# A change to a kernel

A Trainium2 kernel in raw Bass. Each change is traced through the code before it is run; then its result is given, and at the end why.

## The inputs

From the reference program:

~~~python
kernel_name = 'mk_macaron_d1_jaxref_r4_77af8a'
~~~

The reference program's inputs, by name, type and shape:

~~~text
L0_attn_hidden_states: float32 [8, 512, 256]
L0_attn_Wq: float32 [256, 256]
L0_attn_bq: float32 [256]
L0_attn_Wk: float32 [256, 256]
L0_attn_bk: float32 [256]
L0_attn_Wv: float32 [256, 256]
L0_attn_bv: float32 [256]
L0_attn_Wo: float32 [256, 256]
L0_attn_bo: float32 [256]
L0_attn_pos_bias: float32 [16, 128, 128]
L0_ffn_macro_w: float32 [256, 4]
L0_ffn_micro_w: float32 [4, 256, 2]
L0_ffn_gate_w: float32 [8, 256, 512]
L0_ffn_up_w: float32 [8, 256, 512]
L0_ffn_down_w: float32 [8, 512, 256]
~~~

## The kernel

This version passes the check below. Parts that the changes do not touch are left out, as marked.

~~~python
import concourse.bass as bass
from concourse import mybir
from contextlib import ExitStack
F32 = mybir.dt.float32
I32 = mybir.dt.int32
F16 = mybir.dt.float16
ALU = mybir.AluOpType
ACT = mybir.ActivationFunctionType
AX = mybir.AxisListType
P = 128
B, S, D = 8, 512, 256
T = B * S
NT = T // P
TB = S // P
DC = D // P
F = 512
FC = F // P
G, E = 4, 2
NEXP = G * E
NS = NT + G - 1
NR = G + NEXP
C_W, C_MEAN, C_RSTD, C_TOK, RW = D, D + 2, D + 3, D + 4, D + 5
CAP = T + P
SPARE = G * CAP
H, HD = 16, 16
W, STRIDE = 128, 64
NWIN = (S - W) // STRIDE + 1
HQ = 4
NQ = H // HQ
UNITS = NWIN * NQ
HS = 2 * HD
NB = 4
HC = P // HD
LN_EPS = 1e-5
TOPK_EPS = 1e-9
BIG = 3.0e38
CH = DC * F
NGU = 2 * NEXP
NMAT = NGU + NEXP
AHEAD = 2
X_SCALE = 2.0 ** 11
W_SCALE = 2.0 ** 14
H_SCALE = 2.0 ** 15 / (X_SCALE * W_SCALE * (2 * D) ** 2)
WMIN = 1e-12
EXPONENT = 0x7F800000
SCALE_STEPS = 7
LOOK = (4, 5)
SPLIT = (6, 7)
OPEN = 1
NORM_STEPS, ROUTE_STEPS, TABLE_STEPS = 3, 21, 18
CONSTS = 6 + 2 * G + 3 + 3
V_BANK = (6, 6, 7, 6)
NPROJ = 2 * DC + TB
ATTN_LOADS = 9
SHIFTS = 2
def macaron_kernel(nc, x_in, Wq, bq, Wk, bk, Wv, bv, Wo, bo, pos_bias, macro_w, micro_w, gate_w, up_w, down_w, out):
    ctx = ExitStack()
    with ctx:
        def sb(name, shape, dt=F32):
            return ctx.enter_context(nc.sbuf_tensor(name, shape, dt))
        def sem(name):
            return ctx.enter_context(nc.semaphore(name))
        sorted_rows = nc.dram_tensor("sorted_rows", [SPARE + P, RW], F32, kind="Internal").ap()
        saved = nc.dram_tensor("saved", [NGU, P, 2 * CH], F16, kind="Internal").ap()
        mid = nc.dram_tensor("mid", [T + (G + 1) * P, D], F32, kind="Internal").ap()
        w_all = sb("w_all", [P, (NMAT + AHEAD) * CH])
        w16 = w_all[:, :].bitcast(F16)
        gu16 = w16[:, 0:NGU * 2 * CH].rearrange("p (e w h c f) -> p e w h c f", e=NEXP, w=2, h=2, c=DC)
        d16 = w16[:, NGU * 2 * CH:NMAT * 2 * CH].rearrange("p (e h c n) -> p e h c n", e=NEXP, h=2, c=FC)
        def w32(k):
            return w_all[:, (k + AHEAD) * CH:(k + AHEAD + 1) * CH]
        def w_part(k, h):
            return w16[:, (2 * k + h) * CH:(2 * k + h + 1) * CH]
        big = sb("big", [P, NS * RW])
        tiles = big[:, :].rearrange("p (t r) -> p t r", r=RW)
# ... lines 76 to 91 left out
        def rows_in(r, v):
            return v[:, bass.ds(r * TB, TB), :] if type(r) is not int else v[:, r * TB:(r + 1) * TB, :]
# ... lines 94 to 122 left out
        xt = sb("xt", [P, 2, DC, P], F16)
        sl = sb("sl", [P, E, F])
        hb = sb("hb", [P, E, F])
        ht = sb("ht", [P, E, 2, F], F16)
        ew = sb("ew", [P, E])
# ... lines 128 to 133 left out
        back = sb("back", [P, 3])
        yt = sb("yt", [P, D])
        yidx = sb("yidx", [P, 1], I32)
        at = [0]
        def part(*shape):
            n = 1
            for k in shape:
                n *= k
            v = w_all[:, at[0]:at[0] + n]
            at[0] += n
            names = "abcd"[:len(shape)]
            if len(shape) > 1:
                v = v.rearrange(f"p ({' '.join(names)}) -> p {' '.join(names)}",
                                **{c: k for c, k in zip(names, shape)})
            return v
# ... lines 149 to 169 left out
        bank = [ctx.enter_context(nc.psum_tensor(f"bank{i}", [P, 512], F32)) for i in range(8)]
# ... lines 171 to 182 left out
        xt_high, xt_ready, ew_ready = sem("xt_high"), sem("xt_ready"), sem("ew_ready")
        wmax_found, wmax_turned, wmax_diag, wmax_spread = (sem("wmax_found"), sem("wmax_turned"), sem("wmax_diag"),
                                                           sem("wmax_spread"))
        scale_step, scales_ready, w_high, w_low, w_saved = (sem("scale_step"), sem("scales_ready"), sem("w_high"),
                                                            sem("w_low"), sem("w_saved"))
        gu_done, silu_done, h_ready = sem("gu_done"), sem("silu_done"), sem("h_ready")
        ht_psum, ht_high, ht_ready = sem("ht_psum"), sem("ht_high"), sem("ht_ready")
        d_done, y_ready, y_scattered, y_free = sem("d_done"), sem("y_ready"), sem("y_scattered"), sem("y_free")
        aw_loaded, apads_made, nbias_ready, qb_ready, icount_made = (
            sem("aw_loaded"), sem("apads_made"), sem("nbias_ready"), sem("qb_ready"), sem("icount_made"))
        xb_loaded, res_loaded = sem("xb_loaded"), sem("res_loaded")
        proj_done, k_ready, q_ready, v_ready = sem("proj_done"), sem("k_ready"), sem("q_ready"), sem("v_ready")
        km_loaded = [sem("km_loaded0"), sem("km_loaded1")]
        s_done, sb_ready, p_ready = sem("s_done"), sem("sb_ready"), sem("p_ready")
# ... lines 197 to 201 left out
        ctx_zero, acc_done, o_done, res_ready = sem("ctx_zero"), sem("acc_done"), sem("o_done"), sem("res_ready")
        batch_open, unit_open, scatter_open = sem("batch_open"), sem("unit_open"), sem("scatter_open")
        def prep_use(b):
            return b * 2 + (B - 2) if type(b) is not int or b > 1 else B + b
        def route_use(b):
            return b * 2 + (B + 3) if type(b) is not int or b < B - 2 else 2 * B + b
        def flat(v):
            return v.rearrange("p a d -> p (a d)")
        SIDE = {0: ("stats0",),
# ... lines 211 to 234 left out
        SIDE_LAST = {5: ("o0",), 6: ("o1", "add0"), 7: ("o2", "add1"), 8: ("o3", "add2"), 9: ("add3",), 10: ("r_stats0",),
# ... lines 236 to 238 left out
        PREP = ("stats0", "stats1", "norm0", "norm1", "turn_prep", "copy_prep", "k0", "k1", "copy_k0",
                "copy_k1", "q0", "q1", "copy_q0", "copy_q1", "v0", "v1", "v2", "v3",
                "copy_v0", "copy_v1", "copy_v2", "copy_v3")
        def steps(u, first_, last):
            return [s for s in (SIDE_LAST if last else SIDE).get(u, ()) if not (last if s in PREP else first_)]
        def ahead(b, u, last):
            if u + 2 < UNITS:
                return b, u + 2
            return None if last else (b + 1, u + 2 - UNITS)
        def two_by_two(eng, batch):
            batch(0, 0, True, False)
            with eng.Fori(1, B // 2) as i:
                batch(i * 2 - 1, 1, False, False)
                batch(i * 2, 0, False, False)
            batch(B - 1, 1, False, True)
        def which(k):
            return 2 if k >= NGU else k % 2
        def beside(r):
            of = LOOK if r in LOOK else SPLIT
            n = NMAT // len(of)
            k = of.index(r) * n
            return range(k, k + n // 3), range(k + n // 3, k + n)
        block = ctx.enter_context(nc.Block())
        @block.sync
        def _(sp):
            for s in km_loaded:
                sp.sem_inc(s, OPEN)
            def load_x(r, par):
                sp.dma_start(rows_in(r, tiles)[:, :, 0:D], x_in[bass.ds(r, 1)].rearrange("a (t p) d -> p (a t) d", p=P)
                             if type(r) is not int else x_in[r].rearrange("(t p) d -> p t d", p=P)).then_inc(x_loaded[par], 16)
            load_x(0, 0)
            load_x(1, 1)
# ... lines 271 to 285 left out
            def ffn(n):
                t0 = n * NS
                sp.wait_ge(tables_ready, n + 1)
                sp.wait_ge(spare_written, 32)
                sp.wait_ge(scattered[n], 16 * TB * B)
                sp.wait_ge(pads_scattered, 16 * G * (n + 1))
                def load(j):
                    at_ = tile_start[0:1, bass.ds(j, 1)] if type(j) is not int else tile_start[0:1, j:j + 1]
                    row = sp.value_load(at_, min_val=0, max_val=SPARE)
                    dst = tiles[:, j, :] if type(j) is int else flat(tiles[:, bass.ds(j, 1), :])
                    sp.dma_start(dst, sorted_rows[bass.ds(row, P), :]).then_inc(xs_loaded, 16)
                def load_after(j):
                    sp.wait_ge(xs_loaded, (j + t0) * 16)
                    load(j)
                load(0)
                if n == 0:
                    sp.wait_ge(w_low, NMAT)
                    with sp.Fori(1, NGU + 1) as j:
                        load_after(j)
                        k = j - 1
                        sp.dma_start(saved[bass.ds(k, 1)].rearrange("a p n -> p (a n)"),
                                     w16[:, bass.ds(k * (2 * CH), 2 * CH)]).then_inc(w_saved, 16)
                with sp.Fori(1 if n else NGU + 1, NS) as j:
                    load_after(j)
            ffn(0)
            sp.wait_ge(d_done, NS)
            sp.wait_ge(w_saved, 16 * NGU)
            sp.dma_start(wq_s, Wq.rearrange("(c p) n -> p c n", p=P)).then_inc(aw_loaded, 16)
            sp.dma_start(wk_s, Wk.rearrange("(c p) n -> p c n", p=P)).then_inc(aw_loaded, 16)
            sp.dma_start(wv_s, Wv.rearrange("(c p) n -> p c n", p=P)).then_inc(aw_loaded, 16)
            sp.dma_start(nbias, pos_bias.rearrange("h q k -> q h k")).then_inc(aw_loaded, 16)
            sp.dma_start(bv_s, bv.partition_broadcast(P)).then_inc(aw_loaded, 16)
            sp.dma_start(qkb[:, 0, :], bq.rearrange("(c p) -> p c", p=P), allow_slow_non_contiguous=True).then_inc(aw_loaded, 16)
            sp.dma_start(qkb[:, 1, :], bk.rearrange("(c p) -> p c", p=P), allow_slow_non_contiguous=True).then_inc(aw_loaded, 16)
            sp.dma_start(wo_s, Wo.rearrange("(c p) n -> p c n", p=P)).then_inc(aw_loaded, 16)
            sp.dma_start(bo_s, bo.partition_broadcast(P)).then_inc(aw_loaded, 16)
            def rows_of(b):
                if type(b) is int:
                    return mid[b * S:(b + 1) * S, :].rearrange("(t p) d -> p t d", p=P)
                return mid[bass.ds(b * S, S), :].rearrange("(t p) d -> p t d", p=P)
            def load_batch(b):
                sp.dma_start(xb, rows_of(b)).then_inc(xb_loaded, 16)
            def mask_keys(b, half):
                cols = slice(half * S // 2, (half + 1) * S // 2)
                km2 = km.rearrange("p (c h) s -> p c h s", c=DC)
                for h in range(HC):
                    r = HD * h
                    sp.dma_start(km2[r:r + HD, :, h, cols], kt[r:r + HD, :, cols]).then_inc(km_loaded[half], 16)
            def shift_values(b, par):
                sp.wait_ge(v_ready, b * TB + TB)
                v = va[par]
                sp.dma_start(v[0:STRIDE, 1:NWIN:2], v[STRIDE:W, 0:NWIN - 1:2]).then_inc(va_shifted, 16)
                sp.dma_start(v[STRIDE:W, 1:NWIN:2], v[0:STRIDE, 2:NWIN:2]).then_inc(va_shifted, 16)
            def batch(b, par, first_, last):
# ... lines 340 to 342 left out
                if not last:
# ... lines 344 to 350 left out
                    mask_keys(b + 1, 1)
            sp.wait_ge(y_scattered, 16 * NS)
            load_batch(0)
            sp.wait_ge(k_ready, DC)
# ... lines 355 to 390 left out
            def power(k, src, dst):
                pool.wait_ge(var_ready, k + 1)
                pool.tensor_tensor(dst, src, mhalf[:], ALU.pow).then_inc(rstd_ready, 1)
            def scatter(r, k, rows, place_no, counted):
                pool.wait_ge(rstd_ready, k + 1)
                pool.wait_ge(pos_ready, r + 1)
                pool.sem_inc(scatter_open, 1)
                for t in range(TB):
                    pool.indirect_dma_start(sorted_rows, bass.IndirectOffsetOnAxis(ap=pos[:, place_no, t:t + 1], axis=0),
                                            rows[:, t, :], None).then_inc(counted, 16)
            def scatter_pads(n):
                pool.wait_ge(tables_ready, n + 1)
                for g in range(G):
                    pool.indirect_dma_start(sorted_rows, bass.IndirectOffsetOnAxis(ap=pad_pos[:, g:g + 1], axis=0),
                                            pads[:, g, :], None).then_inc(pads_scattered, 16)
            def ffn(n, dst):
                def put(j):
                    pool.wait_ge(y_ready, j + (n * NS + 1) + OPEN)
                    pool.sem_inc(scatter_open, 1)
                    pool.indirect_dma_start(dst, bass.IndirectOffsetOnAxis(ap=yidx[:, 0:1], axis=0),
                                            yt[:], None).then_inc(y_scattered, 16)
                    pool.wait_ge(y_scattered, (j + (n * NS + 1)) * 16)
                    pool.sem_inc(y_free, 1)
                with pool.Fori(0, NS) as j:
                    put(j)
# ... lines 416 to 439 left out
            def accumulate(b, par, n):
                pool.wait_ge(ct_ready, b * NWIN + (n + 1))
                pool.wait_ge(acc_done if n else ctx_zero, b * NWIN + n if n else b + 1)
                win = ctxt[par][:, :, n * STRIDE:n * STRIDE + W]
                pool.tensor_tensor(win, win, ct[:, (par + n) % 2], ALU.add).then_inc(acc_done, 1)
            def bias_residual(b):
                pool.wait_ge(res_loaded, (b + 1) * 16)
                pool.tensor_tensor(stage[:, :, 0:D], stage[:, :, 0:D],
                                   bo_s.unsqueeze(1).to_broadcast([P, TB, D]), ALU.add).then_inc(res_biased, 1)
# ... lines 449 to 475 left out
        def _(act):
            def high(k):
                if k >= AHEAD:
                    act.wait_ge(w_low, k - AHEAD + 1)
                i = which(k)
                nc.scalar.activation(w_part(k, 0), w32(k), ACT.Copy, scale=w_scale[:, i:i + 1]).then_inc(w_high, 1)
            def copy_xnt(k, dst=xnt):
                for c in range(DC):
                    act.wait_ge(xnt_psum, k * DC + (c + 1 + OPEN))
                    nc.scalar.copy(dst[:, c, :], bank[6 + c][:]).then_inc(xnt_ready, 1)
            def exp_logits(r, lg):
                act.wait_ge(logits_done, r + 1)
                nc.scalar.activation(ex[:], lg[:, 0:TB * NR].rearrange("p (t r) -> p t r", r=NR),
                                     ACT.Exp, scale=-1.0).then_inc(ex_ready, 1)
            def ffn(n):
                t0 = n * NS
                def silu(j, e, first_=False):
                    act.wait_ge(gu_done, j * E + (t0 * E + e + 1))
                    if not first_:
                        act.wait_ge(h_ready, j * E + (t0 * E + e - 1))
                    nc.scalar.activation(sl[:, e], bank[2 * e][:], ACT.Silu, scale=back[:, 0:1]).then_inc(silu_done, 1)
                def high_xt(j):
                    act.wait_ge(xt_psum, j + (t0 + 1) + OPEN)
                    nc.scalar.activation(xt[:, 0], bank[7][:, 0:D].rearrange("p (c t) -> p c t", c=DC), ACT.Copy,
                                         scale=X_SCALE).then_inc(xt_high, 1)
                def high_ht(j, e):
                    act.wait_ge(ht_psum, j * E + (t0 * E + e + 1))
                    nc.scalar.copy(ht[:, e, 0], bank[4 + e][:]).then_inc(ht_high, 1)
                nc.scalar.preload_act_table(ACT.Silu)
                high_xt(0)
                silu(0, 0, True)
                high_xt(1)
                silu(0, 1, True)
                high_ht(0, 0)
                with act.Fori(1, NS - 1) as j:
                    silu(j, 0)
                    high_ht(j - 1, 1)
                    high_xt(j + 1)
                    silu(j, 1)
                    high_ht(j, 0)
                j = NS - 1
                silu(j, 0)
                high_ht(j - 1, 1)
                silu(j, 1)
                high_ht(j, 0)
                high_ht(j, 1)
            nc.scalar.preload_act_table(ACT.Exp)
            copy_xnt(0)
            with act.Fori(0, SPLIT[0]) as r:
                exp_logits(r, bank[2])
                copy_xnt(r + 1)
            act.wait_ge(scales_ready, 1)
            for r in SPLIT:
                now, later = beside(r)
# ... lines 530 to 537 left out
            nc.scalar.preload_act_table(ACT.Exp)
            act.wait_ge(aw_loaded, 16 * ATTN_LOADS)
            nc.scalar.mul(qkb[:, 2, :], qkb[:, 0, :], -1.0 / HD ** 0.5).then_inc(qb_ready, 1)
            act.wait_ge(qb_ready, 1)
            def copy_k(b, m):
                act.wait_ge(proj_done, b * NPROJ + (m + 1))
                if m == 0:
                    act.wait_ge(km_loaded[1], b * (16 * HC) + OPEN)
                nc.scalar.activation(kt[:, m, :], bank[6 + m][:], ACT.Identity, bias=qkb[:, 1, m:m + 1]).then_inc(k_ready, 1)
            def copy_q(b, par, m):
                act.wait_ge(proj_done, b * NPROJ + (DC + m + 1))
                nc.scalar.activation(qt[par][:, m, :], bank[6 + m][:], ACT.Identity, bias=qkb[:, 2, m:m + 1],
                                     scale=-1.0 / HD ** 0.5).then_inc(q_ready, 1)
            def copy_values(b, par, n):
                act.wait_ge(pv_done, b * UNITS + (n + 1) * NQ)
                if n or type(b) is not int or b:
                    act.wait_ge(ct_ready, b * NWIN + n)
                nc.scalar.copy(vsum, bank[4 + (par + n) % 2][:, 0:DC * W]).then_inc(vsum_ready, 1)
            def batch(b, par, first_, last):
                for u in range(UNITS):
# ... lines 558 to 593 left out
        def _(pe):
            for s in (xnt_psum, xt_psum, s_done, o_done):
                pe.sem_inc(s, OPEN)
            def transpose(dst, src):
                return nc.tensor.transpose(dst, src, ident[:])
            def turn_batch(k):
                pe.wait_ge(xa_ready, k * TB + TB)
                for c in range(DC):
                    for t in range(TB):
                        tr = transpose(bank[6 + c][:, t * P:(t + 1) * P], xa[:, t, c * P:(c + 1) * P])
                    tr.then_inc(xnt_psum, 1)
            def logits(r, k, lg, src=xnt):
                pe.wait_ge(xnt_ready, k * DC + DC)
                for t in range(TB):
                    for c in range(DC):
                        mm = nc.tensor.matmul(lg[:, t * NR:(t + 1) * NR], src[:, c, t * P:(t + 1) * P], wr[:, c, :],
                                              start=(c == 0), stop=(c == DC - 1))
                mm.then_inc(logits_done, 1)
            def rank(r, rk):
                pe.wait_ge(oh_ready, r + 1)
                nc.tensor.matmul(rk[:, 0:TB * G], tri[:], oh[:].rearrange("p t g -> p (t g)"), start=True, stop=False)
                nc.tensor.matmul(rk[:, 0:TB * G], ones[:], seen[:, 0:TB].rearrange("p t g -> p (t g)"),
                                 start=False, stop=True).then_inc(rank_done, 1)
            def ffn(n, tot):
                t0 = n * NS
                nc.tensor.matmul(tot[:, 0:G], ones[:], seen[:, TB], start=True, stop=True).then_inc(totals_done, 1)
                def tx(j):
                    pe.wait_ge(xn_ready, j + (t0 + 1))
                    pe.wait_ge(xt_ready, j + t0)
                    for c in range(DC):
                        tr = transpose(bank[7][:, c * P:(c + 1) * P], xn[:, c * P:(c + 1) * P])
                    tr.then_inc(xt_psum, 1)
                def parts(chunks):
                    return [(hl, hr, c) for hl, hr in ((0, 0), (0, 1), (1, 0)) for c in range(chunks)]
                def gate_up(j, g, e, first_=False):
                    pe.wait_ge(xt_ready, j + (t0 + 1))
                    if not first_:
                        pe.wait_ge(h_ready, j * E + (t0 * E + e - 1))
                    for w in range(2):
                        for i, (hx, hw, c) in enumerate(parts(DC)):
                            mm = nc.tensor.matmul(bank[2 * e + w][:], xt[:, hx, c, :],
                                                  flat(gu16[:, bass.ds(g * E + e, 1), w, hw, c, :]),
                                                  start=(i == 0), stop=(i == 3 * DC - 1))
                    mm.then_inc(gu_done, 1)
                def th(j, e):
                    pe.wait_ge(h_ready, j * E + (t0 * E + e + 1))
                    pe.wait_ge(ht_ready, j * E + (t0 * E + e - 1) + OPEN)
                    for f in range(FC):
                        tr = transpose(bank[4 + e][:, f * P:(f + 1) * P], hb[:, e, f * P:(f + 1) * P])
                    tr.then_inc(ht_psum, 1)
                def down(j, g, e):
                    pe.wait_ge(ht_ready, j * E + (t0 * E + e + 1) + OPEN)
                    if e == 0:
                        pe.wait_ge(y_ready, j + t0 + OPEN)
                    for i, (hh, hw, f) in enumerate(parts(FC)):
                        mm = nc.tensor.matmul(bank[6][:, 0:D], ht[:, e, hh, f * P:(f + 1) * P],
                                              flat(d16[:, bass.ds(g * E + e, 1), hw, f, :]),
                                              start=(e == 0 and i == 0), stop=(e == E - 1 and i == 3 * FC - 1))
                    if e == E - 1:
                        mm.then_inc(d_done, 1)
                def group(j):
                    at_ = tile_group[0:1, j:j + 1] if type(j) is int else tile_group[0:1, bass.ds(j, 1)]
                    return pe.value_load(at_, min_val=0, max_val=G - 1)
                pe.wait_ge(tables_ready, n + 1)
                pe.wait_ge(w_low, NMAT)
                if n:
                    pe.wait_ge(w_reloaded, 16 * G)
                tx(0)
                g0 = group(0)
                gate_up(0, g0, 0, first_=True)
                gate_up(0, g0, 1, first_=True)
                tx(1)
                th(0, 0)
                with pe.Fori(1, NS - 1) as j:
                    ga = group(j)
                    gb = group(j - 1)
                    gate_up(j, ga, 0)
                    th(j - 1, 1)
                    down(j - 1, gb, 0)
                    gate_up(j, ga, 1)
                    tx(j + 1)
                    th(j, 0)
                    down(j - 1, gb, 1)
                j = NS - 1
                ga, gb = group(j), group(j - 1)
                gate_up(j, ga, 0)
                th(j - 1, 1)
                down(j - 1, gb, 0)
                gate_up(j, ga, 1)
                th(j, 0)
                down(j - 1, gb, 1)
                th(j, 1)
                down(j, ga, 0)
                down(j, ga, 1)
            pe.wait_ge(const_made, CONSTS)
            pe.wait_ge(wr_loaded, 16 * (1 + G))
            turn_batch(0)
            with pe.Fori(0, SPLIT[0]) as r:
# ... lines 692 to 694 left out
            pe.wait_ge(wmax_found, 1)
            nc.tensor.transpose(bank[4][0:3, 0:P], wm[:], ident[:]).then_inc(wmax_turned, 1)
            pe.wait_ge(wmax_diag, 1)
            nc.tensor.matmul(bank[5][:, 0:3], ones[0:3, :], wmt[:, 1:4], start=True, stop=True).then_inc(wmax_spread, 1)
            with pe.Fori(SPLIT[0], B - 1) as r:
                logits(r, r, bank[2])
# ... lines 701 to 707 left out
            def project(m, w):
                for c in range(DC):
                    mm = nc.tensor.matmul(bank[6 + m][:], w[:, c, m * P:(m + 1) * P], xnt[:, c, :],
                                          start=(c == 0), stop=(c == DC - 1))
                mm.then_inc(proj_done, 1)
            def project_v(b, t, ranked):
                if t in (0, 2):
                    pe.wait_ge(q_ready, b * DC + (t // 2 + 1))
                else:
                    pe.wait_ge(v_ready, b * TB + (1 if t == 1 else 2))
                if t == 2 and ranked is not None:
                    pe.wait_ge(pos_ready, ranked)
                for c in range(DC):
                    mm = nc.tensor.matmul(bank[V_BANK[t]][:, 0:D], xnt[:, c, t * P:(t + 1) * P], wv_s[:, c, :],
                                          start=(c == 0), stop=(c == DC - 1))
                mm.then_inc(proj_done, 1)
            def project_out(b, par, t, ready=None):
                if t == 0:
                    pe.wait_ge(acc_done, (b + 1) * NWIN)
                if ready:
                    pe.wait_ge(*ready)
                if t >= 2:
                    pe.wait_ge(res_ready, b * TB + (t - 1) + OPEN)
                for c in range(DC):
                    mm = nc.tensor.matmul(bank[6 + t % 2][:, 0:D], ctxt[par][:, c, t * P:(t + 1) * P], wo_s[:, c, :],
                                          start=(c == 0), stop=(c == DC - 1))
                mm.then_inc(o_done, 1)
# ... lines 735 to 747 left out
            def turn(b, u, early):
                pe.wait_ge(p_ready, b * UNITS + (u + 1))
                if not early:
                    pe.wait_ge(pt_ready, b * UNITS + (u - 1))
                for h in range(HQ):
                    tr = transpose(bank[2 + u % 2][:, h * W:(h + 1) * W], prob[:, u % NB, h])
                tr.then_inc(pt_psum, 1)
# ... lines 755 to 769 left out
            def factors(b, par, n):
                pe.wait_ge(rexp_ready, b * NWIN + (n + 1))
                pe.wait_ge(vsum_ready, b * NWIN + (n + 1))
                for m in range(DC):
                    mm = nc.tensor.matmul(bank[4 + (par + n) % 2][:, (DC + m) * W:(DC + m + 1) * W],
                                          rexp[:, m * HC:(m + 1) * HC, :].rearrange("p h i -> p (h i)"), ident[:],
                                          start=True, stop=True)
                mm.then_inc(rb_done, 1)
            def batch(b, par, first_, last):
                for u in range(UNITS):
# ... lines 780 to 792 left out
                    for s in steps(u, first_, last):
# ... lines 794 to 814 left out
                        if s == "turn_route":
                            pe.wait_ge(res_ready, b * TB + OPEN)
                            if not last:
                                pe.wait_ge(k_ready, b * DC + 2 * DC)
# ... lines 819 to 840 left out
            for t in range(TB):
                project_out(B - 1, 1, t, (xnt_ready, route_use(B - 2) * DC + DC) if t < 2 else None)
            pe.wait_ge(res_ready, B * TB + OPEN)
            turn_batch(route_use(B - 1))
            logits(2 * B - 1, route_use(B - 1), bank[7], xnt_r)
            rank(2 * B - 1, bank[6])
            ffn(1, bank[7])
        @block.vector
        def _(dve):
            for s in (ht_ready, y_ready, res_ready):
                dve.sem_inc(s, OPEN)
            class Chain:
                def __init__(self, name, start):
                    self.name, self.start, self.n = name, start, 0
                def __call__(self, ins):
                    self.n += 1
                    ins.then_inc(self.name, 1)
                    dve.wait_ge(self.name, self.start + self.n)
            def bc(v, axis, shape):
                return v.unsqueeze(axis).to_broadcast(shape)
            def whole(parts):
                said = None
                for said in parts:
                    pass
                return said
            def norm_stats(k, src, mean):
# ... lines 867 to 879 left out
                assert step.n == NORM_STEPS
                nc.vector.tensor_tensor(var, v, dd, ALU.add).then_inc(var_ready, 1)
            def normalise(k, src, mean, rstd, half=None):
                dve.wait_ge(rstd_ready, k + 1)
                dve.wait_ge(xnt_psum, k * DC + OPEN)
                for t in range(TB) if half is None else range(half * TB // 2, (half + 1) * TB // 2):
                    nc.vector.tensor_scalar(xa[:, t, :], src[:, t, 0:D], mean[:, t:t + 1], rstd[:, t:t + 1],
                                            ALU.subtract, ALU.mult).then_inc(xa_ready, 1)
            def stats_route(k, st, st_i, tile0):
                tok = token_no[:, bass.ds(tile0, TB)] if type(tile0) is not int else token_no[:, tile0:tile0 + TB]
                nc.vector.tensor_copy(st_i[:, :, C_TOK], tok)
                yield from norm_stats(k, st, st[:, :, C_MEAN])
            def norm_route(k, st, half=None):
                normalise(k, st, st[:, :, C_MEAN], st[:, :, C_RSTD], half)
# ... lines 894 to 923 left out
            def find_place(r, place_no, rk, step):
                dve.wait_ge(rank_done, r + 1)
                step(nc.vector.tensor_tensor(place[:], rk[:, 0:TB * G].rearrange("p (t g) -> p t g", g=G),
                                             bc(gcap[:], 1, [P, TB, G]), ALU.add))
                step(nc.vector.tensor_tensor(place[:], place[:], oh[:], ALU.mult))
                step(nc.vector.tensor_reduce(posf[:], place[:], AX.X, ALU.add))
                assert step.n == ROUTE_STEPS - 1, step.n
                dst = pos[:, place_no] if type(place_no) is int else flat(pos[:, bass.ds(place_no, 1)])
                step(nc.vector.tensor_copy(dst, posf[:]))
                dve.sem_inc(pos_ready, 1)
# ... lines 934 to 965 left out
            def ffn(n):
                t0 = n * NS
                def of_tile(v, j, lo, hi):
                    if type(j) is int:
                        return v[:, j, lo:hi]
                    return flat(v[:, bass.ds(j, 1), lo:hi])
                def norm_tile(j):
                    dve.wait_ge(xs_loaded, (j + (t0 + 1)) * 16)
                    dve.wait_ge(xt_psum, j + t0 + OPEN)
                    nc.vector.tensor_scalar(xn[:], of_tile(tiles, j, 0, D), of_tile(tiles, j, C_MEAN, C_MEAN + 1),
                                            of_tile(tiles, j, C_RSTD, C_RSTD + 1), ALU.subtract, ALU.mult).then_inc(xn_ready, 1)
                def product(j, e, first_=False):
                    dve.wait_ge(silu_done, j * E + (t0 * E + e + 1))
                    if not first_:
                        dve.wait_ge(ht_psum, j * E + (t0 * E + e - 1))
                    if e == 0:
                        dve.wait_ge(ew_ready, j + (t0 + 1))
                    nc.vector.scalar_tensor_tensor(out=hb[:, e], in0=bank[2 * e + 1][:], scalar=ew[:, e:e + 1],
                                                   in1=sl[:, e], op0=ALU.mult, op1=ALU.mult).then_inc(h_ready, 1)
                def expert_weights(j, first_=False):
                    if not first_:
                        dve.wait_ge(h_ready, j * E + t0 * E)
                    nc.vector.tensor_scalar(ew[:], of_tile(tiles, j, C_W, C_W + E), back[:, 1:2], None,
                                            ALU.mult).then_inc(ew_ready, 1)
                def low_xt(j):
                    dve.wait_ge(xt_high, j + (t0 + 1))
                    nc.vector.scalar_tensor_tensor(out=xt[:, 1], in0=bank[7][:, 0:D].rearrange("p (c t) -> p c t", c=DC),
                                                   scalar=X_SCALE, in1=xt[:, 0], op0=ALU.mult,
                                                   op1=ALU.subtract).then_inc(xt_ready, 1)
                def low_ht(j, e):
                    dve.wait_ge(ht_high, j * E + (t0 * E + e + 1))
                    nc.vector.tensor_tensor(ht[:, e, 1], bank[4 + e][:], ht[:, e, 0], ALU.subtract).then_inc(ht_ready, 1)
                def finish(j):
                    dve.wait_ge(d_done, j + (t0 + 1))
                    dve.wait_ge(y_free, j + t0 + OPEN)
                    nc.vector.tensor_copy(yidx[:], of_tile(tiles_i, j, C_TOK, C_TOK + 1))
                    nc.vector.scalar_tensor_tensor(out=yt[:], in0=bank[6][:, 0:D], scalar=back[:, 2:3], in1=of_tile(tiles, j, 0, D),
                                                   op0=ALU.mult, op1=ALU.add).then_inc(y_ready, 1)
                norm_tile(0)
                expert_weights(0, first_=True)
                low_xt(0)
                norm_tile(1)
                product(0, 0, first_=True)
                low_xt(1)
                product(0, 1, first_=True)
                low_ht(0, 0)
                expert_weights(1)
                with dve.Fori(1, NS - 1) as j:
                    product(j, 0)
                    low_ht(j - 1, 1)
                    norm_tile(j + 1)
                    low_xt(j + 1)
                    product(j, 1)
                    low_ht(j, 0)
                    expert_weights(j + 1)
                    finish(j - 1)
                j = NS - 1
                product(j, 0)
                low_ht(j - 1, 1)
                product(j, 1)
                low_ht(j, 0)
                finish(j - 1)
                low_ht(j, 1)
                finish(j)
            dve.wait_ge(const_made, CONSTS)
            dve.wait_ge(x_loaded[0], 16)
            whole(stats_route(0, rows_in(0, tiles), rows_in(0, tiles_i), 0))
            norm_route(0, rows_in(0, tiles))
            def largest(k):
                nc.vector.tensor_reduce(wmax[:, k:k + 1], w32(k), AX.X, ALU.max, apply_absolute_value=True)
            def scales():
# ... lines 1037 to 1040 left out
                step(nc.vector.tensor_reduce(wmt[:, 0:1], bank[4][0:3, 0:P], AX.X, ALU.max))
                nc.vector.tensor_scalar(wmt[:, 1:4], ident[0:3, 0:3], wmt[:, 0:1], None, ALU.mult).then_inc(wmax_diag, 1)
                dve.wait_ge(wmax_spread, 1)
                step(nc.vector.tensor_scalar(wm[:], bank[5][:, 0:3], WMIN, None, ALU.max))
# ... lines 1045 to 1054 left out
            def low(k):
                dve.wait_ge(w_high, k + 1)
                i = which(k)
                nc.vector.scalar_tensor_tensor(out=w_part(k, 1), in0=w32(k), scalar=w_scale[:, i:i + 1],
                                               in1=w_part(k, 0), op0=ALU.mult, op1=ALU.subtract).then_inc(w_low, 1)
            def route(r, x_count, between=None):
                now, later = beside(r) if between else ((), ())
# ... lines 1062 to 1076 left out
            def came(r):
                return x_loaded[r % 2], 16 * (r // 2 + 1)
# ... lines 1079 to 1096 left out
            def copy_v(b, par, t):
                def pairs(v):
                    return v.rearrange("p (a e i) -> p a e i", e=2, i=HD)
                dve.wait_ge(proj_done, b * NPROJ + (2 * DC + t + 1))
                dst = va[par][:, 2 * t].rearrange("p (a b) (f i) -> p a (b f) i", b=2, i=HD)[:, :, 0:4:3, :]
                nc.vector.tensor_tensor(dst, pairs(bank[V_BANK[t]][:, 0:D]), pairs(bv_s), ALU.add).then_inc(v_ready, 1)
            def biased(b, u, early=False):
                dve.wait_ge(s_done, b * UNITS + (u + 1) + OPEN)
                if not early:
                    dve.wait_ge(p_ready, b * UNITS + (u - NB + 1))
                dve.sem_inc(unit_open, 1)
                for h in range(HQ):
                    i = nc.vector.tensor_tensor_reduce(out=sbias[:, u % NB, h], in0=bank[u % 2][:, h * W:(h + 1) * W],
                                                       in1=nbias[:, (u % NQ) * HQ + h], scale=1.0, scalar=BIG,
                                                       op0=ALU.add, op1=ALU.min, accum_out=nmax[:, u % NB, h:h + 1])
                i.then_inc(sb_ready, 1)
            def copy_pt(b, u, early):
                dve.wait_ge(pt_psum, b * UNITS + (u + 1))
                if not early:
                    dve.wait_ge(pv_done, b * UNITS + (u - 1))
                nc.vector.tensor_copy(pt_s[:, u % 2], bank[2 + u % 2][:]).then_inc(pt_ready, 1)
            def inverse(b, par, n, early=False):
                dve.wait_ge(p_ready, b * UNITS + (n + 1) * NQ)
                nc.vector.reciprocal(rinv, rsum[:, (par + n) % 2]).then_inc(rinv_ready, 1)
                dve.wait_ge(rinv_ready, b * NWIN + (n + 1))
                if not early:
                    dve.wait_ge(rb_done, b * NWIN + n)
                nc.vector.tensor_scalar(rexp[:], bc(rinv, 2, [P, H, HD]), inv_count[:, n:n + 1], None,
                                        ALU.mult).then_inc(rexp_ready, 1)
            def weigh(b, par, n, early=False):
                dve.wait_ge(rb_done, b * NWIN + (n + 1))
                dve.wait_ge(vsum_ready, b * NWIN + (n + 1))
                if not early:
                    dve.wait_ge(acc_done, b * NWIN + (n - 1))
                nc.vector.tensor_tensor(ct[:, (par + n) % 2], bank[4 + (par + n) % 2][:, DC * W:2 * DC * W].rearrange("p (c k) -> p c k", c=DC),
                                        vsum.rearrange("p (c k) -> p c k", c=DC), ALU.mult).then_inc(ct_ready, 1)
            def add_residual(b, t):
                dve.wait_ge(res_biased, b + 1)
                dve.wait_ge(o_done, b * TB + (t + 1) + OPEN)
                nc.vector.tensor_tensor(stage[:, t, 0:D], bank[6 + t % 2][:, 0:D], stage[:, t, 0:D],
                                        ALU.add).then_inc(res_ready, 1)
# ... lines 1138 to 1198 left out
_INS = ['L0_attn_hidden_states', 'L0_attn_Wq', 'L0_attn_bq', 'L0_attn_Wk', 'L0_attn_bk', 'L0_attn_Wv', 'L0_attn_bv',
        'L0_attn_Wo', 'L0_attn_bo', 'L0_attn_pos_bias', 'L0_ffn_macro_w', 'L0_ffn_micro_w', 'L0_ffn_gate_w',
        'L0_ffn_up_w', 'L0_ffn_down_w']
def kernel(**inputs):
# ... lines 1203 to 1208 left out
    for name in _INS:
        a = _np.ascontiguousarray(inputs[name])
        arrays[f"in_{name}"] = a
        args.append(nc.dram_tensor(f"in_{name}", a.shape, _mybir.dt.from_np(a.dtype), kind="ExternalInput").ap())
    args.append(nc.dram_tensor("out_0", (T + (G + 1) * P, D), F32, kind="ExternalOutput").ap())
# ... lines 1214 to 1217 left out
~~~

## The check

Each version is built for the chip and then run in the instruction-level simulator with its race detector on. The run must end, and the outputs must be finite and agree with the reference within bounds. A version can fail by a data race, a semaphore race, a deadlock, NaN or inf, wrong values, a read of memory that it has not written, or a refusal by the build. The simulator fills memory that was never written with NaN and refuses most reads of bytes that still belong to an earlier tile. The race detector takes semaphore waits and drains, with what follows from them, as order. Queue order serves between TensorE's matmuls and transposes, except in the row-tile case below; on another engine it does not order a compute instruction's write after an earlier compute instruction's read, whatever the distance. It also counts as data races, when nothing orders them, two engines on one PSUM bank and 32-partition quadrant, reads included; two matmuls from different row tiles of one tiling mode into one bank and quadrant; and two Pool instructions in which different Q7 cores both read or both write the same 16 partitions, the cores being counted from each operand's start partition. A wait on an engine's compute instruction covers its earlier compute instructions. Most reads of SBUF or PSUM bytes last written under another tensor's name are refused, padding included.

## Change 1, to the kernel above

~~~diff
--- before.py
+++ after.py
@@ -186,8 +186,9 @@
         scale_step, scales_ready, w_high, w_low, w_saved = (sem("scale_step"), sem("scales_ready"), sem("w_high"),
                                                             sem("w_low"), sem("w_saved"))
         gu_done, silu_done, h_ready = sem("gu_done"), sem("silu_done"), sem("h_ready")
-        ht_psum, ht_high, ht_ready = sem("ht_psum"), sem("ht_high"), sem("ht_ready")
-        d_done, y_ready, y_scattered, y_free = sem("d_done"), sem("y_ready"), sem("y_scattered"), sem("y_free")
+        ht_high, ht_ready = sem("ht_high"), sem("ht_ready")
+        e_done, y_half, y_ready, y_scattered, y_free = (sem("e_done"), sem("y_half"), sem("y_ready"), sem("y_scattered"),
+                                                        sem("y_free"))
         aw_loaded, apads_made, nbias_ready, qb_ready, icount_made = (
             sem("aw_loaded"), sem("apads_made"), sem("nbias_ready"), sem("qb_ready"), sem("icount_made"))
         xb_loaded, res_loaded = sem("xb_loaded"), sem("res_loaded")
@@ -308,7 +309,7 @@
                 with sp.Fori(1 if n else NGU + 1, NS) as j:
                     load_after(j)
             ffn(0)
-            sp.wait_ge(d_done, NS)
+            sp.wait_ge(e_done, NS * E)
             sp.wait_ge(w_saved, 16 * NGU)
             sp.dma_start(wq_s, Wq.rearrange("(c p) n -> p c n", p=P)).then_inc(aw_loaded, 16)
             sp.dma_start(wk_s, Wk.rearrange("(c p) n -> p c n", p=P)).then_inc(aw_loaded, 16)
@@ -498,15 +499,17 @@
                     act.wait_ge(xt_psum, j + (t0 + 1) + OPEN)
                     nc.scalar.activation(xt[:, 0], bank[7][:, 0:D].rearrange("p (c t) -> p c t", c=DC), ACT.Copy,
                                          scale=X_SCALE).then_inc(xt_high, 1)
-                def high_ht(j, e):
-                    act.wait_ge(ht_psum, j * E + (t0 * E + e + 1))
-                    nc.scalar.copy(ht[:, e, 0], bank[4 + e][:]).then_inc(ht_high, 1)
+                def high_ht(j, e, first_=False):
+                    act.wait_ge(h_ready, j * E + (t0 * E + e + 1))
+                    if not first_:
+                        act.wait_ge(e_done, j * E + (t0 * E + e - 1))
+                    nc.scalar.copy(ht[:, e, 0], hb[:, e]).then_inc(ht_high, 1)
                 nc.scalar.preload_act_table(ACT.Silu)
                 high_xt(0)
                 silu(0, 0, True)
                 high_xt(1)
                 silu(0, 1, True)
-                high_ht(0, 0)
+                high_ht(0, 0, n == 0)
                 with act.Fori(1, NS - 1) as j:
                     silu(j, 0)
                     high_ht(j - 1, 1)
@@ -630,27 +633,21 @@
                     if not first_:
                         pe.wait_ge(h_ready, j * E + (t0 * E + e - 1))
                     for w in range(2):
-                        for i, (hx, hw, c) in enumerate(parts(DC)):
-                            mm = nc.tensor.matmul(bank[2 * e + w][:], xt[:, hx, c, :],
-                                                  flat(gu16[:, bass.ds(g * E + e, 1), w, hw, c, :]),
-                                                  start=(i == 0), stop=(i == 3 * DC - 1))
+                        for f in range(FC):
+                            cols = slice(f * P, (f + 1) * P)
+                            for i, (hw, hx, c) in enumerate(parts(DC)):
+                                mm = nc.tensor.matmul(bank[2 * e + w][:, cols],
+                                                      flat(gu16[:, bass.ds(g * E + e, 1), w, hw, c, cols]), xt[:, hx, c, :],
+                                                      start=(i == 0), stop=(i == 3 * DC - 1))
                     mm.then_inc(gu_done, 1)
-                def th(j, e):
-                    pe.wait_ge(h_ready, j * E + (t0 * E + e + 1))
-                    pe.wait_ge(ht_ready, j * E + (t0 * E + e - 1) + OPEN)
-                    for f in range(FC):
-                        tr = transpose(bank[4 + e][:, f * P:(f + 1) * P], hb[:, e, f * P:(f + 1) * P])
-                    tr.then_inc(ht_psum, 1)
                 def down(j, g, e):
                     pe.wait_ge(ht_ready, j * E + (t0 * E + e + 1) + OPEN)
-                    if e == 0:
-                        pe.wait_ge(y_ready, j + t0 + OPEN)
+                    pe.wait_ge(y_ready if e else y_half, j + t0 + OPEN)
                     for i, (hh, hw, f) in enumerate(parts(FC)):
-                        mm = nc.tensor.matmul(bank[6][:, 0:D], ht[:, e, hh, f * P:(f + 1) * P],
+                        mm = nc.tensor.matmul(bank[4 + e][:, 0:D], ht[:, e, hh, f * P:(f + 1) * P],
                                               flat(d16[:, bass.ds(g * E + e, 1), hw, f, :]),
-                                              start=(e == 0 and i == 0), stop=(e == E - 1 and i == 3 * FC - 1))
-                    if e == E - 1:
-                        mm.then_inc(d_done, 1)
+                                              start=(i == 0), stop=(i == 3 * FC - 1))
+                    mm.then_inc(e_done, 1)
                 def group(j):
                     at_ = tile_group[0:1, j:j + 1] if type(j) is int else tile_group[0:1, bass.ds(j, 1)]
                     return pe.value_load(at_, min_val=0, max_val=G - 1)
@@ -663,26 +660,20 @@
                 gate_up(0, g0, 0, first_=True)
                 gate_up(0, g0, 1, first_=True)
                 tx(1)
-                th(0, 0)
                 with pe.Fori(1, NS - 1) as j:
                     ga = group(j)
                     gb = group(j - 1)
                     gate_up(j, ga, 0)
-                    th(j - 1, 1)
                     down(j - 1, gb, 0)
                     gate_up(j, ga, 1)
                     tx(j + 1)
-                    th(j, 0)
                     down(j - 1, gb, 1)
                 j = NS - 1
                 ga, gb = group(j), group(j - 1)
                 gate_up(j, ga, 0)
-                th(j - 1, 1)
                 down(j - 1, gb, 0)
                 gate_up(j, ga, 1)
-                th(j, 0)
                 down(j - 1, gb, 1)
-                th(j, 1)
                 down(j, ga, 0)
                 down(j, ga, 1)
             pe.wait_ge(const_made, CONSTS)
@@ -847,7 +838,7 @@
             ffn(1, bank[7])
         @block.vector
         def _(dve):
-            for s in (ht_ready, y_ready, res_ready):
+            for s in (ht_ready, y_half, y_ready, res_ready):
                 dve.sem_inc(s, OPEN)
             class Chain:
                 def __init__(self, name, start):
@@ -977,15 +968,12 @@
                 def product(j, e, first_=False):
                     dve.wait_ge(silu_done, j * E + (t0 * E + e + 1))
                     if not first_:
-                        dve.wait_ge(ht_psum, j * E + (t0 * E + e - 1))
-                    if e == 0:
-                        dve.wait_ge(ew_ready, j + (t0 + 1))
-                    nc.vector.scalar_tensor_tensor(out=hb[:, e], in0=bank[2 * e + 1][:], scalar=ew[:, e:e + 1],
+                        dve.wait_ge(ht_ready, j * E + (t0 * E + e - 1) + OPEN)
+                    nc.vector.scalar_tensor_tensor(out=hb[:, e], in0=bank[2 * e + 1][:], scalar=back[:, 1:2],
                                                    in1=sl[:, e], op0=ALU.mult, op1=ALU.mult).then_inc(h_ready, 1)
-                def expert_weights(j, first_=False):
-                    if not first_:
-                        dve.wait_ge(h_ready, j * E + t0 * E)
-                    nc.vector.tensor_scalar(ew[:], of_tile(tiles, j, C_W, C_W + E), back[:, 1:2], None,
+                def expert_weights(j):
+                    dve.wait_ge(y_ready, j + t0 + OPEN)
+                    nc.vector.tensor_scalar(ew[:], of_tile(tiles, j, C_W, C_W + E), back[:, 2:3], None,
                                             ALU.mult).then_inc(ew_ready, 1)
                 def low_xt(j):
                     dve.wait_ge(xt_high, j + (t0 + 1))
@@ -994,22 +982,25 @@
                                                    op1=ALU.subtract).then_inc(xt_ready, 1)
                 def low_ht(j, e):
                     dve.wait_ge(ht_high, j * E + (t0 * E + e + 1))
-                    nc.vector.tensor_tensor(ht[:, e, 1], bank[4 + e][:], ht[:, e, 0], ALU.subtract).then_inc(ht_ready, 1)
+                    nc.vector.tensor_tensor(ht[:, e, 1], hb[:, e], ht[:, e, 0], ALU.subtract).then_inc(ht_ready, 1)
                 def finish(j):
-                    dve.wait_ge(d_done, j + (t0 + 1))
+                    dve.wait_ge(e_done, j * E + (t0 * E + 1))
                     dve.wait_ge(y_free, j + t0 + OPEN)
+                    dve.wait_ge(ew_ready, j + (t0 + 1))
                     nc.vector.tensor_copy(yidx[:], of_tile(tiles_i, j, C_TOK, C_TOK + 1))
-                    nc.vector.scalar_tensor_tensor(out=yt[:], in0=bank[6][:, 0:D], scalar=back[:, 2:3], in1=of_tile(tiles, j, 0, D),
+                    nc.vector.scalar_tensor_tensor(out=yt[:], in0=bank[4][:, 0:D], scalar=ew[:, 0:1], in1=of_tile(tiles, j, 0, D),
+                                                   op0=ALU.mult, op1=ALU.add).then_inc(y_half, 1)
+                    dve.wait_ge(e_done, j * E + (t0 * E + E))
+                    dve.wait_ge(y_half, j + (t0 + 1) + OPEN)
+                    nc.vector.scalar_tensor_tensor(out=yt[:], in0=bank[5][:, 0:D], scalar=ew[:, 1:2], in1=yt[:],
                                                    op0=ALU.mult, op1=ALU.add).then_inc(y_ready, 1)
                 norm_tile(0)
-                expert_weights(0, first_=True)
                 low_xt(0)
                 norm_tile(1)
                 product(0, 0, first_=True)
                 low_xt(1)
                 product(0, 1, first_=True)
                 low_ht(0, 0)
-                expert_weights(1)
                 with dve.Fori(1, NS - 1) as j:
                     product(j, 0)
                     low_ht(j - 1, 1)
@@ -1017,15 +1008,17 @@
                     low_xt(j + 1)
                     product(j, 1)
                     low_ht(j, 0)
-                    expert_weights(j + 1)
+                    expert_weights(j - 1)
                     finish(j - 1)
                 j = NS - 1
                 product(j, 0)
                 low_ht(j - 1, 1)
                 product(j, 1)
                 low_ht(j, 0)
+                expert_weights(j - 1)
                 finish(j - 1)
                 low_ht(j, 1)
+                expert_weights(j)
                 finish(j)
             dve.wait_ge(const_made, CONSTS)
             dve.wait_ge(x_loaded[0], 16)
~~~

### Trace

1. The diff, hunk by hunk.
   - Semaphores: `ht_psum` and `d_done` go, `e_done` and `y_half` come, so the count is unchanged.
   - SP: the wait before the attention loads becomes `e_done >= NS * E`.
   - ACT `high_ht`: source becomes `hb[:, e]` instead of bank 4+e, with waits on `h_ready` and `e_done`.
   - PE `gate_up`: operands are swapped and each bank is written in four column blocks. `th` is deleted.
   - PE `down`: writes `bank[4 + e][:, 0:D]`, one group per expert, waits on `y_half` or `y_ready`, and increments `e_done` each time.
   - DVE: `y_half` is opened. `product` scales by `back[:, 1:2]` and waits on `ht_ready`. `expert_weights` is `tiles * back[:, 2:3]`, made just before `finish`. `low_ht` reads `hb`. `finish` runs in two halves.

2. Shapes of `gate_up`. The stationary operand is `gu16[..., cols]`, d on partitions and 128 hidden columns; the moving operand is `xt[:, hx, c, :]`, d by 128 tokens. The product is hidden by tokens, in columns f*128 to f*128+127. `hb[:, e]` and `ht[:, e, hh]` keep this form, so `ht[:, e, hh, f*P:(f+1)*P]` is hidden chunk f by tokens. `down` needs exactly that as its stationary operand against `d16[..., f, :]`. The removed transposes produced the same layout, with chunk f in columns f*P. The swap is consistent.

3. Do the four groups in one bank clear each other? `start=(i == 0)` clears bits of the whole 2 KiB bank in the written quadrants. Groups f=0..3 run one after another and each is complete (6 matmuls) before the next starts. Per the Trainium skill's PSUM page only bits are cleared, not data, so finished blocks keep their sums. The parts (0,0), (0,1), (1,0), renamed hw, hx, still cover high·high, high·low and low·high.

4. Operand legality. `flat(gu16[:, ds, w, hw, c, cols])` is [P,1,128] flattened to [P,128], fp16, with a register start. The dynamic operand now sits on the stationary side. The Trainium skill does not say that a register offset is refused there, and no printed line forbids it. The outputs are fp32 slices of 128 or 256 columns inside a bank. `low_ht` reads fp32 `hb` and fp16 `ht`, both from partition 0, so no quadrants differ.

5. Algebra. Before: hb = up·(w·back1)·silu, and yt = sum·back2 + x. After: hb = up·back1·silu, and yt = s0·(w0·back2) + x, then + s1·(w1·back2). These are equal up to rounding. Can fp16 `ht` overflow without w? `H_SCALE` carries 2^15 and a (2D)² bound with no router term visible in it. If the weights were at most 1, the old hb was no larger than the new one, and the bound is stated without w. The lines of `scales` and `choose` are partly left out, so the bound is not fully provable. 2^15 leaves a factor of two below the fp16 limit.

6. `hb` reuse. `product(j,e)` waits `ht_ready >= jE+e-1+OPEN`. `low_ht(j-1,e)` brings the semaphore to (j-1)·2+e+1+1 = 2j+e-1+1, so they match. For j=1, e=0 this is 2: the opening one plus `low_ht(0,0)`. For j=34, e=1 it is 69: `low_ht(33,1)`, issued earlier in that tail. The ACT reader finished first, because `low_ht` waits on `ht_high`. Write to read: `high_ht` waits `h_ready` 2j+e+1, and `low_ht` inherits that. In the second ffn, `product(0,e)` has no such wait; `silu_done` comes from `gate_up`, behind the first ffn's last `down` on PE, which had waited on `ht_ready`.

7. `ht` reuse. `high_ht(j,e)` waits `e_done >= 2j+e-1`, exactly the count after `down(j-1,e)`. `low_ht` follows through `ht_high`. For n=1, tile 0: the values are 2·35-1=69 (`down(34,0)`) and 70 (`down(34,1)`), both right. For n=0 the call (0,0) skips the wait and (0,1) in the loop at j=1 waits for 0.

8. Is a register-computed wait for 0 a problem? The other loop waits, such as `y_ready` at j-1+OPEN, get an opening increment. `e_done` has none, so at j=1 this one is 0. A greater-or-equal test with 0 is already met and no increment is relied upon. Static zeros occur already in `tx(0)`. The printed lines do not show why `OPEN` was introduced; this stays a residual risk.

9. Bank 4 and 5 reuse. `down(j,0)` waits `y_half >= j+t0+1`, that is the first half of `finish(j-1)`, the reader of bank 4. `down(j,1)` waits `y_ready >= j+t0+1`, the reader of bank 5. While DVE reads bank 4, PE may write bank 5, which is another bank. The tail: `down(34,0)` waits `y_half` 35, given by `finish(33)`. `silu` and `product` use banks 0 to 3 under unchanged waits: `gu_done` follows both w, and PE finishes in order.
   Crossing into attention: the last `finish` now reads 4 and 5, and SP loads `xb` only after `y_scattered` 16·NS, which depends on `y_ready`. Attention matmuls need that batch. Entering the second ffn, PE has waited for the final `acc_done`, behind every `ct_ready` and so the last bank 4/5 reads.

10. `ew`, `yt`, `back`. `expert_weights(j)` waits `y_ready >= j+t0+OPEN`, so both halves of `finish(j-1)` have read `ew`. `finish` waits `ew_ready` j+t0+1. The calls are 0..32 in iterations 1..33 (argument j-1), then 33 and 34, making 35 per ffn. The first `yt` write waits `y_free`; the second half waits `y_half >= j+t0+1+OPEN` before reading `yt` in place. Pool waits `y_ready`, whose increment sits after both halves and after the `yidx` copy. `back[:, 1:2]` is read in `product` after `silu_done`, and ACT got there through `scales_ready`.

11. Removed waits. `th` carried `h_ready` and `ht_ready` waits. `h_ready` moved to `high_ht`; the bank guard is no longer needed because no transpose writes the bank. `product` lost `ew_ready` but no longer reads `ew`. Removing `expert_weights(0)` and `(1)` leaves `norm_tile`, `low_xt` and `product` with waits of their own. The SP overwrite of `w_all` waits `e_done` 70, all `down` matmuls of the first ffn.

12. Does any cycle close? First trip, j=1. PE: `gate_up(1,0)` needs `low_xt(1)` and `product(0,0)`, both before the DVE loop; `down(0,0)` needs `low_ht(0,0)`, also before it, and `y_half` 1. DVE: `product(1,0)`, then `low_ht(0,1)` needing ACT `high_ht(0,1)`, needing `product(0,1)`. PE `tx(2)` needs `norm_tile(2)`, then `low_xt(2)`. `gate_up(1,1)` gives `product(1,1)`. ACT `high_ht(1,0)` needs `e_done` 1 from `down(0,0)`. DVE `finish(0)` needs `e_done` 1 and 2; `down(0,1)` needs `low_ht(0,1)` and `y_ready` 1. Nothing is circular.
    Middle, j=17: `down(16,0)` needs `y_half` 17 from `finish(15)`, at the end of DVE trip 16. That needs `down(15,1)` at the end of PE trip 16. Fine.
    Tail: `low_ht(34,1)` needs `high_ht(34,1)` with `e_done` 68, `down(33,1)`, whose own needs are `low_ht(33,1)` and `finish(32)`. `finish(34)` then needs `down(34,1)`, after `y_ready` 35 from `finish(33)`. It ends.

13. Weighing. No race, deadlock or arithmetic fault was found in the printed lines. The riskiest new access is `down` writing bank 4 while `finish` reads it, closed by `pe.wait_ge(y_ready if e else y_half, j + t0 + OPEN)`. The residue is the zero-valued loop wait, the dynamic stationary operand, and the left-out scale lines. The forecast is that the version passes.

Verdict before the run: it passes the check (chance of passing: 83 in 100).

### Result

The version passed the check.

## Why change 1 passed

A near version failed with a data race:

~~~text
PsumBankConflict: PSUM bank conflict (core 0): DVE READ(bank6) and the earlier PE WRITE(bank6) both use PSUM bank 6, partitions 0-31, and nothing orders them: the earlier instruction is PE instruction #369 and engine DVE is only synchronized with PE instructions through #357.
Prior Instruction I-3615 :  PE Matmult out=[dt.float32@bank6_set+256:[[512, 128], [1, 256]]] in=[dt.float16@w_all_set:R[PE_tmp_3581][[53248, 128], [1, 256]], dt.float16@ht_set+1920:[[2048, 128], [1, 128]]] start_tensor_calc=False stop_tensor_calc=True tile_size=(128, 128) tile_position=(0, 0)  update:S[e_done]++1
[cut]
~~~

From that version to this one (the hunks that bear on the fault; one other is left out):

~~~diff
--- before.py
+++ after.py
@@ -648,8 +643,7 @@
                 def down(j, g, e):
                     pe.wait_ge(ht_ready, j * E + (t0 * E + e + 1) + OPEN)
-                    if e == 0:
-                        pe.wait_ge(y_ready, j + t0 + OPEN)
+                    pe.wait_ge(y_ready if e else y_half, j + t0 + OPEN)
                     for i, (hh, hw, f) in enumerate(parts(FC)):
-                        mm = nc.tensor.matmul(bank[6][:, e * D:(e + 1) * D], ht[:, e, hh, f * P:(f + 1) * P],
+                        mm = nc.tensor.matmul(bank[4 + e][:, 0:D], ht[:, e, hh, f * P:(f + 1) * P],
                                               flat(d16[:, bass.ds(g * E + e, 1), hw, f, :]),
                                               start=(i == 0), stop=(i == 3 * FC - 1))
@@ -845,5 +839,5 @@
         @block.vector
         def _(dve):
-            for s in (ht_ready, y_ready, res_ready):
+            for s in (ht_ready, y_half, y_ready, res_ready):
                 dve.sem_inc(s, OPEN)
             class Chain:
@@ -995,9 +989,9 @@
                     dve.wait_ge(ew_ready, j + (t0 + 1))
                     nc.vector.tensor_copy(yidx[:], of_tile(tiles_i, j, C_TOK, C_TOK + 1))
-                    nc.vector.scalar_tensor_tensor(out=yt[:], in0=bank[6][:, 0:D], scalar=ew[:, 0:1], in1=of_tile(tiles, j, 0, D),
+                    nc.vector.scalar_tensor_tensor(out=yt[:], in0=bank[4][:, 0:D], scalar=ew[:, 0:1], in1=of_tile(tiles, j, 0, D),
                                                    op0=ALU.mult, op1=ALU.add).then_inc(y_half, 1)
                     dve.wait_ge(e_done, j * E + (t0 * E + E))
-                    dve.wait_ge(y_half, j + (t0 + 1))
-                    nc.vector.scalar_tensor_tensor(out=yt[:], in0=bank[6][:, D:2 * D], scalar=ew[:, 1:2], in1=yt[:],
+                    dve.wait_ge(y_half, j + (t0 + 1) + OPEN)
+                    nc.vector.scalar_tensor_tensor(out=yt[:], in0=bank[5][:, 0:D], scalar=ew[:, 1:2], in1=yt[:],
                                                    op0=ALU.mult, op1=ALU.add).then_inc(y_ready, 1)
                 norm_tile(0)
~~~

`finish(j)` starts on expert 0's sum after `e_done` reaches `j * E + (t0 * E + 1)`, so PE may still be running `down(j, ·, 1)`. That overlap is where the split could most easily break.

In the near version both experts shared bank 6, in columns `e * D` onward. The message names a DVE read of bank 6 and PE instruction #369, which writes at `bank6_set+256` and updates `e_done`. DVE was synchronized through #357, and the gap of 12 equals expert 1's `3 * FC` matmuls. The DVE instruction is not named; likely it is the first half of `finish`. Disjoint columns do not help, since the check's rule (and the Trainium skill's PSUM page) goes by bank and 32-partition quadrant.

Here `bank[4 + e][:, 0:D]` puts expert 1 in bank 5 while DVE reads bank 4. Reuse is closed by `pe.wait_ge(y_ready if e else y_half, j + t0 + OPEN)`. `down(j, ·, 0)` needs `y_half` at j+t0+1, which the bank 4 read of `finish(j-1)` gives, and `down(j, ·, 1)` needs the same count of `y_ready`, which the bank 5 read gives. The opening increment of `y_half` makes both counts fit, and `finish` adds `OPEN` to its own wait. The rest also holds: `ht` waits on `e_done`, and `hb` on `ht_ready`.

The trace in hindsight. The forecast was right. Step 9 decided it: it found bank 5 written while bank 4 is read, and the two reuse waits; step 13 names that wait.

Step 8 is false where it says "The other loop waits, such as `y_ready` at j-1+OPEN, get an opening increment". `silu` waits in the loop on `h_ready`, and `gate_up` does too, with no opening; at j=1, e=0, n=0 the value is 1. Its own zero for `e_done` is right.

The pass settles, for the simulator, the zero-valued loop wait, the register-offset stationary operand and, for the test's inputs, the range left open in step 5. That last doubt rested on the left-out scale lines. Nothing about the chip was run.

To carry over. When one accumulated result is split into parts that are read while later parts are still being computed, check that each concurrent write is in another PSUM bank or 32-partition quadrant, not just other columns, and that each bank's next write waits on a count that covers its own reader.
